# A change to a kernel

A Trainium2 kernel in Tile. Each change is traced through the code before it is run; then its result is given, and at the end why.

## The reference

~~~python
import numpy as np
import jax
import jax.numpy as jnp
def _softmax(x, axis=-1):
    return jax.nn.softmax(x, axis=axis)
def _gelu(x):
    return jax.nn.gelu(x, approximate=True)
def _silu(x):
    return jax.nn.silu(x)
def _sigmoid(x):
    return jax.nn.sigmoid(x)
def _layernorm(x, axis=-1, eps=1e-05):
    m = jnp.mean(x, axis=axis, keepdims=True)
    v = jnp.var(x, axis=axis, keepdims=True)
    return (x - m) / jnp.sqrt(v + eps)
def _scatter_add(tgt, idx, src, axis=0):
    return tgt.at[idx].add(src)
def _segment_sum(src, seg, n):
    return jax.ops.segment_sum(src, seg, n)
kernel_name = 'mk_sandwich_d1_jaxref_r4_83e46d'
def setup_inputs(seed: int=0):
    np.random.seed(seed)
    _w = jnp.asarray
    def _L0_attn_setup():
        import jax, jax.numpy as jnp
        import numpy as np
        D_MODEL = 256
        NUM_HEADS = 16
        HEAD_DIM = D_MODEL // NUM_HEADS
        key = jax.random.key(seed)
        ks = jax.random.split(key, 5)
        B, S = (1, 1024)
        scale = 0.02
        return {'x': jax.random.normal(ks[0], (B, S, D_MODEL), dtype=jnp.float32), 'w_q': jax.random.normal(ks[1], (D_MODEL, D_MODEL), dtype=jnp.float32) * scale, 'w_k': jax.random.normal(ks[2], (D_MODEL, D_MODEL), dtype=jnp.float32) * scale, 'w_v': jax.random.normal(ks[3], (D_MODEL, D_MODEL), dtype=jnp.float32) * scale, 'w_o': jax.random.normal(ks[4], (D_MODEL, D_MODEL), dtype=jnp.float32) * scale}
    _L0_attn_in = _L0_attn_setup()
    def _L0_ffn_setup():
        import jax, jax.numpy as jnp
        import numpy as np
        DIM = 256
        def _reference_tuple_inner(x, W_r, W_k, W_v, mu_r, mu_k):
            B, T, C = x.shape
            x_prev = jnp.concatenate([jnp.zeros((B, 1, C), x.dtype), x[:, :-1, :]], axis=1)
            xr = mu_r * x + (1.0 - mu_r) * x_prev
            xk = mu_k * x + (1.0 - mu_k) * x_prev
            r = jax.nn.sigmoid(jnp.einsum('btc,dc->btd', xr, W_r))
            k = jnp.einsum('btc,dc->btd', xk, W_k)
            k_act = jnp.square(jax.nn.relu(k))
            out = r * jnp.einsum('btc,dc->btd', k_act, W_v)
            new_state = x[:, -1, :]
            return (out, new_state)
        key = jax.random.key(seed)
        ks = jax.random.split(key, 6)
        B, T, C = (8, 512, DIM)
        x = jax.random.normal(ks[0], (B, T, C), dtype=jnp.float32)
        s = 1.0 / np.sqrt(C)
        W_r = jax.random.uniform(ks[1], (C, C), jnp.float32, -s, s)
        W_k = jax.random.uniform(ks[2], (C, C), jnp.float32, -s, s)
        W_v = jax.random.uniform(ks[3], (C, C), jnp.float32, -s, s)
        mu_r = jax.random.uniform(ks[4], (C,), jnp.float32)
        mu_k = jax.random.uniform(ks[5], (C,), jnp.float32)
        return {'x': x, 'W_r': W_r, 'W_k': W_k, 'W_v': W_v, 'mu_r': mu_r, 'mu_k': mu_k}
    _L0_ffn_in = _L0_ffn_setup()
    _d = {'L0_attn_x': _L0_attn_in['x'], 'L0_attn_w_q': _L0_attn_in['w_q'], 'L0_attn_w_k': _L0_attn_in['w_k'], 'L0_attn_w_v': _L0_attn_in['w_v'], 'L0_attn_w_o': _L0_attn_in['w_o'], 'L0_ffn_W_r': _L0_ffn_in['W_r'], 'L0_ffn_W_k': _L0_ffn_in['W_k'], 'L0_ffn_W_v': _L0_ffn_in['W_v'], 'L0_ffn_mu_r': _L0_ffn_in['mu_r'], 'L0_ffn_mu_k': _L0_ffn_in['mu_k']}
    _x0 = _d['L0_attn_x']
    _d['L0_attn_x'] = jax.random.normal(jax.random.fold_in(jax.random.key(seed), 1), (8, 1024, 256), dtype=_x0.dtype)
    del _x0
    return _d
def reference(L0_attn_x, L0_attn_w_q, L0_attn_w_k, L0_attn_w_v, L0_attn_w_o, L0_ffn_W_r, L0_ffn_W_k, L0_ffn_W_v, L0_ffn_mu_r, L0_ffn_mu_k):
    def _L0_attn_ref(x, w_q, w_k, w_v, w_o):
        import jax, jax.numpy as jnp
        import numpy as np
        D_MODEL = 256
        NUM_HEADS = 16
        HEAD_DIM = D_MODEL // NUM_HEADS
        B, S, _ = x.shape
        q = x @ w_q.T
        k = x @ w_k.T
        v = x @ w_v.T
        q = q.reshape(B, S, NUM_HEADS, HEAD_DIM)
        k = k.reshape(B, S, NUM_HEADS, HEAD_DIM)
        v = v.reshape(B, S, NUM_HEADS, HEAD_DIM)
        scale = HEAD_DIM ** (-0.5)
        scores = jnp.einsum('bqhd,bkhd->bhqk', q, k) * scale
        weights = jax.nn.softmax(scores, axis=-1)
        out = jnp.einsum('bhqk,bkhd->bqhd', weights, v)
        concat = out.reshape(B, S, D_MODEL)
        return concat @ w_o.T
    def _L0_ffn_ref(x, W_r, W_k, W_v, mu_r, mu_k):
        import jax, jax.numpy as jnp
        import numpy as np
        DIM = 256
        def _reference_tuple_inner(x, W_r, W_k, W_v, mu_r, mu_k):
            B, T, C = x.shape
            x_prev = jnp.concatenate([jnp.zeros((B, 1, C), x.dtype), x[:, :-1, :]], axis=1)
            xr = mu_r * x + (1.0 - mu_r) * x_prev
            xk = mu_k * x + (1.0 - mu_k) * x_prev
            r = jax.nn.sigmoid(jnp.einsum('btc,dc->btd', xr, W_r))
            k = jnp.einsum('btc,dc->btd', xk, W_k)
            k_act = jnp.square(jax.nn.relu(k))
            out = r * jnp.einsum('btc,dc->btd', k_act, W_v)
            new_state = x[:, -1, :]
            return (out, new_state)
        return _reference_tuple_inner(x, W_r, W_k, W_v, mu_r, mu_k)[0]
    x = L0_attn_x
    x = x + _layernorm(_L0_attn_ref(_layernorm(x, axis=-1), L0_attn_w_q, L0_attn_w_k, L0_attn_w_v, L0_attn_w_o), axis=-1)
    x = x + _layernorm(_L0_ffn_ref(_layernorm(x, axis=-1), L0_ffn_W_r, L0_ffn_W_k, L0_ffn_W_v, L0_ffn_mu_r, L0_ffn_mu_k), axis=-1)
    return x
_drawn_inputs = setup_inputs
def setup_inputs(seed=0):
    import zlib
    import numpy as np
    out = dict(_drawn_inputs(seed))
    spreads = {}
    factors = {}
    for name, (base, spread) in spreads.items():
        noise = np.random.default_rng([zlib.crc32(name.encode()), seed]).standard_normal(out[name].shape)
        drawn = base * np.exp(spread * noise) if base else spread * noise
        out[name] = jnp.asarray(drawn.astype(out[name].dtype))
    for name, factor in factors.items():
        out[name] = (out[name] * factor).astype(out[name].dtype)
    return out
~~~

## The kernel

This version passes the check below.

~~~python
from collections import deque
from contextlib import ExitStack
import concourse.bass as bass
import concourse.tile as tile
from concourse import mybir
from concourse.masks import make_block_diagonal, make_identity
from concourse._compat import with_exitstack
F32 = mybir.dt.float32
F32R = mybir.dt.float32r
BF16 = mybir.dt.bfloat16
I32 = mybir.dt.int32
AF = mybir.ActivationFunctionType
ALU = mybir.AluOpType
AX = mybir.AxisListType
PSUM = bass.MemoryType.PSUM
DRAM = bass.MemoryType.DRAM
PE = mybir.EngineType.PE
EPS = 1e-5
BOUND_FREE = 30.0
BOUND_LIMIT = 49.0
TINY = 1e-37
QPIECE = (0, 0, 1, 0, 2, 1)
KPIECE = (0, 1, 0, 2, 0, 1)
WQ, WK, WV, WO, WR, WKF, WVF = range(7)
@with_exitstack
def tile_sandwich(
    ctx: ExitStack,
    tc: tile.TileContext,
    x: bass.AP,
    wT: bass.AP,
    mu: bass.AP,
    out: bass.AP,
):
    nc = tc.nc
    B, T, D = x.shape
    P = 128
    H, HD = 16, 16
    NKT = T // P
    NQH = T // 512
    NC = 2
    HC = H // NC
    CORE = H * HD // NC
    cpool = ctx.enter_context(tc.tile_pool(name="cpool", bufs=1))
    dpool = ctx.enter_context(tc.tile_pool(name="dpool", bufs=2, space=DRAM))
    xp = ctx.enter_context(tc.tile_pool(name="xp", bufs=1))
    t4 = ctx.enter_context(tc.tile_pool(name="t4", bufs=6))
    t2 = ctx.enter_context(tc.tile_pool(name="t2", bufs=2))
    pp = ctx.enter_context(tc.tile_pool(name="pp", bufs=5))
    sm = ctx.enter_context(tc.tile_pool(name="sm", bufs=4))
    ps_s = ctx.enter_context(tc.tile_pool(name="ps_s", bufs=3, space=PSUM))
    ps_u = ctx.enter_context(tc.tile_pool(name="ps_u", bufs=1, space=PSUM))
    ps_d = ctx.enter_context(tc.tile_pool(name="ps_d", bufs=1, space=PSUM))
    ident = cpool.tile([P, P], F32, name="ident")
    make_identity(nc, ident)
    bdiag = cpool.tile([P, P], F32, name="bdiag")
    make_block_diagonal(nc, bdiag, HD)
    npow = cpool.tile([P, 4], F32, name="npow")
    nc.gpsimd.memset(npow, -0.5)
    ppow = cpool.tile([P, 8], F32, name="ppow")
    nc.gpsimd.memset(ppow, 0.5)
    mu_sb = cpool.tile([P, 2, 2], F32, name="mu_sb")
    nc.sync.dma_start(mu_sb, mu)
    QS = [cpool.tile([97, HC, 512], BF16, name=f"qs{i}") for i in range(3)]
    KS = [cpool.tile([97, HC, T], BF16, name=f"ks{c}") for c in range(NC)]
    V = [cpool.tile([P, NKT, H, 32], F32, name=f"v{i}") for i in range(2)]
    for qs in QS:
        nc.gpsimd.memset(qs[96:97], 1.0)
    wh = cpool.tile([P, 7, 2, D], F32R, name="wh")
    wl = cpool.tile([P, 7, 2, D], F32R, name="wl")
    flag = cpool.tile([P, 1], I32, name="flag")
    def dense_ps(name):
        return ps_d.tile([P, 512], F32, tag="d", name=name)
    def rows(t, b, lo, n):
        return t[bass.ds(b, 1), lo : lo + n, :].rearrange(
            "o (t p) d -> p (o t) d", p=P
        )
    def load_x(b, half, name):
        t = xp.tile([P, 4, D], F32, tag="x", name=name)
        nc.sync.dma_start(
            t, rows(x, b, half * 512, 512)
        )
        return t
    def row_stats(src, n, eps, name):
        st = sm.tile([P, n, 6], F32, tag="st", name=f"st_{name}")
        mv = sm.tile([P, n, 2], F32, tag="mv", name=f"mv_{name}")
        for i in range(n):
            nc.vector.bn_stats(st[:, i, :], src(i))
        for i in range(n):
            nc.vector.bn_aggr(mv[:, i, :], st[:, i, :])
        ve = sm.tile([P, n, 1], F32, tag="ve", name=f"ve_{name}")
        nc.vector.tensor_scalar(ve, mv[:, :, 1:2], eps, None, op0=ALU.add)
        rs = sm.tile([P, n, 1], F32, tag="rs", name=f"rs_{name}")
        nc.gpsimd.tensor_tensor(
            rs, ve, npow[:, 0:n].rearrange("p (n o) -> p n o", o=1), op=ALU.pow
        )
        return mv, rs
    def normalise(dst, src, mv, rs, i):
        nc.vector.tensor_scalar(
            dst, src, mv[:, i, 0:1], rs[:, i, 0:1], op0=ALU.subtract, op1=ALU.mult
        )
    def mm3(ps, ah, al, bh, bl):
        prods = [(ah, bh), (ah, bl), (al, bh)]
        n = 0
        for a, b_ in prods:
            for cc in range(2):
                nc.tensor.matmul(ps, a(cc), b_(cc), start=(n == 0), stop=(n == 5))
                n += 1
    def pre_half(b, half, dst, vt, nm):
        st = {}
        def load():
            xt = load_x(b, half, f"x_{nm}")
            mv, rs = row_stats(lambda i: xt[:, i, :], 4, EPS, f"a{nm}")
            for i in range(4):
                normalise(xt[:, i, :], xt[:, i, :], mv, rs, i)
            st["x"] = xt
        def transp(cc):
            if cc == 0:
                load()
                st["h"] = t4.tile([P, 2, 512], F32R, tag="t4", name=f"n1h_{nm}")
                st["l"] = t4.tile([P, 2, 512], F32R, tag="t4", name=f"n1l_{nm}")
            ps = dense_ps(f"tp_{nm}_{cc}")
            for i in range(4):
                nc.tensor.transpose(
                    ps[:, i * P : i * P + P], st["x"][:, i, cc * P : cc * P + P], ident
                )
            nc.scalar.copy(st["h"][:, cc, :], ps)
            nc.vector.tensor_sub(st["l"][:, cc, :], ps, st["h"][:, cc, :].bitcast(F32))
        def qk(which, c):
            w = WQ if which == 0 else WK
            ps = dense_ps(f"qk_{nm}_{which}{c}")
            sl = slice(c * P, c * P + P)
            mm3(
                ps,
                lambda cc: wh[:, w, cc, sl],
                lambda cc: wl[:, w, cc, sl],
                lambda cc: st["h"][:, cc, :],
                lambda cc: st["l"][:, cc, :],
            )
            pc = t2.tile([P, 3, 512], BF16, tag="pc", name=f"pc_{nm}_{which}{c}")
            nc.scalar.copy(pc[:, 0, :], ps)
            r = t2.tile([P, 512], F32, tag="r", name=f"r_{nm}_{which}{c}")
            nc.vector.tensor_sub(r, ps, pc[:, 0, :])
            nc.vector.tensor_copy(pc[:, 1, :], r)
            nc.gpsimd.tensor_sub(pc[:, 2, :], r, pc[:, 1, :])
            nc.sync.dma_start(dst[which][c][:, :, half * 512 : half * 512 + 512], pc)
        def vv(pr):
            ps = dense_ps(f"v_{nm}_{pr}")
            for i in range(2):
                tt = 2 * pr + i
                sl = slice(tt * P, tt * P + P)
                mm3(
                    ps[:, i * D : i * D + D],
                    lambda cc: st["h"][:, cc, sl],
                    lambda cc: st["l"][:, cc, sl],
                    lambda cc: wh[:, WV, cc, :],
                    lambda cc: wl[:, WV, cc, :],
                )
            kt = half * 4 + 2 * pr
            nc.vector.tensor_copy(
                vt[:, kt : kt + 2, :, 0:HD].rearrange("p k h d -> p (k h) d"),
                ps.rearrange("p (n d) -> p n d", d=HD),
            )
        jobs = [lambda cc=cc: transp(cc) for cc in range(2)]
        for c in range(NC):
            jobs += [lambda c=c: qk(1, c), lambda c=c: qk(0, c)]
        jobs += [lambda pr=pr: vv(pr) for pr in range(2)]
        return jobs
    def load_k(dst, c, halves=(slice(0, 1024),)):
        for sl in halves:
            for j in range(6):
                nc.sync.dma_start(
                    KS[c][16 * j : 16 * j + 16, :, sl],
                    dst[1][c][:, KPIECE[j], sl].rearrange("(h d) t -> d h t", d=HD),
                )
    def load_q(dst, c, qh, slot):
        for j in range(6):
            nc.sync.dma_start(
                QS[slot][16 * j : 16 * j + 16, :, :],
                dst[0][c][:, QPIECE[j], qh * 512 : qh * 512 + 512].rearrange(
                    "(h d) t -> d h t", d=HD
                ),
            )
    def piece_dram(nm):
        return [
            [
                dpool.tile([P, 3, T], BF16, tag=f"pd{w}{c}", name=f"pd_{nm}_{w}{c}")
                for c in range(NC)
            ]
            for w in range(2)
        ]
    def evacuate_u(u, ud, hg, nm):
        ub = t2.tile([P, 512], F32, tag="ub", name=f"ub_{nm}")
        nc.vector.tensor_copy(ub, u)
        nc.sync.dma_start(ud[hg], ub)
    def post_half(b, half, ud, prev_last, nm):
        st = {}
        def combine():
            udr = ud.rearrange("g (j r) t -> (g j) r t", r=32)
            ls = sm.tile([P, 64], F32, tag="ls", name=f"ls_{nm}")
            nc.sync.dma_start(
                ls, udr[:, 16, :].rearrange("h (a t) -> h a t", t=64)
            )
            uc = t4.tile([P, 2, 512], F32, tag="t4", name=f"uc_{nm}")
            for c in range(NC):
                nc.sync.dma_start(
                    uc[:, c, :],
                    udr[c * HC : c * HC + HC, 0:HD, :],
                )
            nc.vector.tensor_scalar(ls, ls, TINY, None, op0=ALU.max)
            nc.vector.reciprocal(ls, ls)
            rd = dpool.tile([H, 512], F32, tag="rd", name=f"rd_{nm}")
            nc.sync.dma_start(rd.rearrange("h (a t) -> h a t", t=64), ls)
            lb = t4.tile([P, 2, 512], F32, tag="t4", name=f"lb_{nm}")
            for c in range(NC):
                nc.sync.dma_start(
                    lb[:, c, :],
                    rd[c * HC : c * HC + HC, :]
                    .rearrange("h (o t) -> h o t", o=1)
                    .to_broadcast([HC, HD, 512]),
                )
            nc.gpsimd.tensor_mul(uc, uc, lb)
            ah = t4.tile([P, 2, 512], F32R, tag="t4", name=f"ah_{nm}")
            al = t4.tile([P, 2, 512], F32R, tag="t4", name=f"al_{nm}")
            nc.scalar.copy(ah, uc)
            nc.gpsimd.tensor_sub(al, uc, ah.bitcast(F32))
            st["ah"], st["al"] = ah, al
            xt = xp.tile([P, 4, D], F32, tag="x1", bufs=2, name=f"x1_{nm}")
            nc.sync.dma_start(
                xt,
                rows(x, b, half * 512, 512),
            )
            st["x"] = xt
            st["n2"] = t4.tile([P, 4, D], F32, tag="t4", name=f"n2_{nm}")
        def oproj(pr):
            if pr == 0:
                combine()
            ps = dense_ps(f"o_{nm}_{pr}")
            for i in range(2):
                tt = 2 * pr + i
                sl = slice(tt * P, tt * P + P)
                mm3(
                    ps[:, i * D : i * D + D],
                    lambda cc: st["ah"][:, cc, sl],
                    lambda cc: st["al"][:, cc, sl],
                    lambda cc: wh[:, WO, cc, :],
                    lambda cc: wl[:, WO, cc, :],
                )
            y = t2.tile([P, 2, D], F32, tag="y", name=f"y_{nm}_{pr}")
            nc.scalar.copy(y, ps.rearrange("p (n d) -> p n d", d=D))
            mv, rs = row_stats(lambda i: y[:, i, :], 2, EPS, f"b{nm}{pr}")
            for i in range(2):
                normalise(y[:, i, :], y[:, i, :], mv, rs, i)
            x1 = st["x"][:, 2 * pr : 2 * pr + 2, :]
            nc.gpsimd.tensor_add(x1, x1, y)
            mv, rs = row_stats(lambda i: x1[:, i, :], 2, EPS, f"c{nm}{pr}")
            for i in range(2):
                normalise(st["n2"][:, 2 * pr + i, :], x1[:, i, :], mv, rs, i)
        def transp(cc):
            if cc == 0:
                st["nt"] = t4.tile([P, 2, 513], F32, tag="nt", bufs=1, name=f"nt_{nm}")
                st["dl"] = t4.tile([P, 2, 512], F32, tag="t4", name=f"dl_{nm}")
                for f in range(2):
                    st["h", f] = t4.tile([P, 2, 512], F32R, tag="t4", name=f"mh_{nm}_{f}")
                    st["l", f] = t4.tile([P, 2, 512], F32R, tag="t4", name=f"ml_{nm}_{f}")
                if half == 0:
                    nc.gpsimd.memset(st["nt"][:, :, 0:1], 0.0)
                else:
                    nc.gpsimd.tensor_copy(st["nt"][:, :, 0:1], prev_last)
            ps = dense_ps(f"t2_{nm}_{cc}")
            for i in range(4):
                nc.tensor.transpose(
                    ps[:, i * P : i * P + P], st["n2"][:, i, cc * P : cc * P + P], ident
                )
            nt = st["nt"][:, cc, :]
            nc.scalar.copy(nt[:, 1:513], ps)
            if half == 0:
                nc.gpsimd.tensor_copy(prev_last[:, cc, :], nt[:, 512:513])
            dl = st["dl"][:, cc, :]
            nc.gpsimd.tensor_sub(dl, nt[:, 1:513], nt[:, 0:512])
            for f in range(2):
                mx = t2.tile([P, 512], F32, tag="mx", name=f"mx_{nm}_{cc}{f}")
                nc.vector.scalar_tensor_tensor(
                    mx, dl, mu_sb[:, f, cc : cc + 1], nt[:, 0:512], op0=ALU.mult, op1=ALU.add
                )
                nc.scalar.copy(st["h", f][:, cc, :], mx)
                nc.gpsimd.tensor_sub(
                    st["l", f][:, cc, :], mx, st["h", f][:, cc, :].bitcast(F32)
                )
        def rproj(pr):
            ps = dense_ps(f"r_{nm}_{pr}")
            for i in range(2):
                tt = 2 * pr + i
                sl = slice(tt * P, tt * P + P)
                mm3(
                    ps[:, i * D : i * D + D],
                    lambda cc: st["h", 0][:, cc, sl],
                    lambda cc: st["l", 0][:, cc, sl],
                    lambda cc: wh[:, WR, cc, :],
                    lambda cc: wl[:, WR, cc, :],
                )
            th = t2.tile([P, 512], F32, tag="th", bufs=2, name=f"th_{nm}_{pr}")
            nc.scalar.activation(th, ps, AF.Tanh, scale=0.5)
            st["th", pr] = th
        def kproj(dc):
            if dc == 0:
                st["kh"] = t4.tile([P, 2, 512], F32R, tag="t4", name=f"kh_{nm}")
                st["kl"] = t4.tile([P, 2, 512], F32R, tag="t4", name=f"kl_{nm}")
            ps = dense_ps(f"k_{nm}_{dc}")
            sl = slice(dc * P, dc * P + P)
            mm3(
                ps,
                lambda cc: wh[:, WKF, cc, sl],
                lambda cc: wl[:, WKF, cc, sl],
                lambda cc: st["h", 1][:, cc, :],
                lambda cc: st["l", 1][:, cc, :],
            )
            rl = t2.tile([P, 512], F32, tag="mx", name=f"rl_{nm}_{dc}")
            nc.scalar.activation(rl, ps, AF.Relu)
            kk = t2.tile([P, 512], F32, tag="r", name=f"kk_{nm}_{dc}")
            nc.gpsimd.tensor_mul(kk, rl, rl)
            nc.vector.tensor_copy(st["kh"][:, dc, :], kk)
            nc.vector.tensor_sub(
                st["kl"][:, dc, :], kk, st["kh"][:, dc, :].bitcast(F32)
            )
        def vproj(pr):
            ps = dense_ps(f"f_{nm}_{pr}")
            for i in range(2):
                tt = 2 * pr + i
                sl = slice(tt * P, tt * P + P)
                mm3(
                    ps[:, i * D : i * D + D],
                    lambda cc: st["kh"][:, cc, sl],
                    lambda cc: st["kl"][:, cc, sl],
                    lambda cc: wh[:, WVF, cc, :],
                    lambda cc: wl[:, WVF, cc, :],
                )
            f2 = t2.tile([P, 2, D], F32, tag="y", name=f"f2_{nm}_{pr}")
            nc.vector.scalar_tensor_tensor(
                f2.rearrange("p n d -> p (n d)"),
                st["th", pr],
                1.0,
                ps,
                op0=ALU.add,
                op1=ALU.mult,
            )
            mv, rs = row_stats(lambda i: f2[:, i, :], 2, 4.0 * EPS, f"d{nm}{pr}")
            for i in range(2):
                normalise(f2[:, i, :], f2[:, i, :], mv, rs, i)
            x1 = st["x"][:, 2 * pr : 2 * pr + 2, :]
            nc.gpsimd.tensor_add(x1, x1, f2)
            lo = half * 512 + pr * 256
            nc.sync.dma_start(
                rows(out, b, lo, 256), x1
            )
        jobs = []
        for fn in (oproj, transp, rproj, kproj, vproj):
            jobs += [lambda fn=fn, i=i: fn(i) for i in range(2)]
        return jobs
    def weights():
        for m in (WK, WQ, WV, WO, WR, WKF, WVF):
            s = t2.tile([P, 2, D], F32, tag="y", name=f"ws_{m}")
            nc.sync.dma_start(s, wT[:, m])
            nc.scalar.copy(wh[:, m], s)
            nc.vector.tensor_sub(wl[:, m], s, wh[:, m].bitcast(F32))
    def shift_rows():
        ok = sm.tile([P, NC, 8], F32, tag="ok", bufs=1, name="ok")
        for c in range(NC):
            sl = slice(c * P, c * P + P)
            g = []
            for m in (WQ, WK):
                gp = dense_ps(f"g_{c}_{m}")
                mm3(
                    gp[:, 0:P],
                    lambda cc: wh[:, m, cc, sl],
                    lambda cc: wl[:, m, cc, sl],
                    lambda cc: wh[:, m, cc, sl],
                    lambda cc: wl[:, m, cc, sl],
                )
                gs = t2.tile([P, P], F32, tag="r", name=f"gs_{c}_{m}")
                nc.vector.tensor_copy(gs, gp[:, 0:P])
                g.append(gs)
            nc.vector.tensor_mul(g[0], g[0], bdiag)
            nc.vector.tensor_mul(g[0], g[0], g[1])
            rs = sm.tile([P, 1], F32, tag="rsum", name=f"rsum_{c}")
            nc.vector.tensor_reduce(rs, g[0], axis=AX.X, op=ALU.add)
            rs32 = t2.tile([P, 32], F32, tag="mx", name=f"rs32_{c}")
            nc.vector.tensor_copy(rs32, rs.to_broadcast([P, 32]))
            hp = dense_ps(f"hp_{c}")
            nc.tensor.matmul(
                hp[96:128, 0:8],
                rs32,
                bdiag.rearrange("p (h d) -> p h d", d=HD)[:, :, 0],
                start=True,
                stop=True,
                tile_position=(0, 96),
            )
            fs = sm.tile([P, 8], F32, tag="fs", name=f"fs_{c}")
            nc.vector.tensor_copy(fs[96:97], hp[96:97, 0:8])
            nc.gpsimd.tensor_tensor(fs[96:97], fs[96:97], ppow[96:97], op=ALU.pow)
            nc.vector.tensor_scalar(
                ok[96:97, c, :], fs[96:97], BOUND_LIMIT / 64.0, None, op0=ALU.is_le
            )
            nc.vector.tensor_scalar(
                fs[96:97], fs[96:97], -256.0, 4.0 * BOUND_FREE, op0=ALU.mult, op1=ALU.add
            )
            nc.vector.tensor_scalar(fs[96:97], fs[96:97], 0.0, None, op0=ALU.min)
            nc.vector.tensor_copy(
                KS[c][96:97, :, :],
                fs[96:97].rearrange("p (h o) -> p h o", o=1).to_broadcast([1, HC, T]),
            )
        om = sm.tile([P, 1], F32, tag="om", bufs=1, name="om")
        nc.vector.tensor_reduce(
            om[96:97], ok[96:97].rearrange("p c h -> p (c h)"), axis=AX.X, op=ALU.min
        )
        nc.vector.tensor_scalar(
            om[96:97], om[96:97], -1.0, 1.0, op0=ALU.mult, op1=ALU.add
        )
        nc.vector.tensor_copy(flag[96:97], om[96:97])
    for vt in V:
        nc.gpsimd.memset(
            vt.rearrange("p k h r -> p (k h) r")[:, :, HD:32], 1.0
        )
    with tc.manual_schedule(engines={PE}):
        weights()
        pd = piece_dram("0")
        for half in range(2):
            for i, j in enumerate(pre_half(0, half, pd, V[0], f"0{half}")):
                j()
                if half == 0 and i == 3:
                    shift_rows()
        two = (slice(0, 512), slice(512, 1024))
        load_k(pd, 0, two)
        load_q(pd, 0, 0, 0)
        load_q(pd, 0, 1, 1)
        load_k(pd, 1)
        LAG = 1
        step = 0
        pend = deque()
        queue = deque()
        def run_av():
            fn = pend.popleft()
            fn()
        def unit(b, c, qh, g, slot, ud, hook):
            ctxu = {}
            for kt in range(NKT):
                pts = []
                for pr in range(2):
                    s = ps_s.tile([P, 1024], F32, tag="s", name=f"s_{b}{c}{qh}{g}{kt}{pr}")
                    for i in range(2):
                        hl = 4 * g + 2 * pr + i
                        nc.tensor.matmul(
                            s[:, i * 512 : i * 512 + 512],
                            KS[c][:, hl, kt * P : kt * P + P],
                            QS[slot][:, hl, :],
                            start=True,
                            stop=True,
                        )
                    pt = pp.tile([P, 1024], F32, tag="p", name=f"p_{b}{c}{qh}{g}{kt}{pr}")
                    nc.scalar.activation(pt, s, AF.Exp, scale=0.25)
                    pts.append(pt)
                def av(kt=kt, pts=pts):
                    if kt == 0:
                        ctxu["u"] = ps_u.tile([P, 512], F32, tag="u", name=f"u_{b}{c}{qh}{g}")
                    u = ctxu["u"]
                    for j in range(4):
                        nc.tensor.matmul(
                            u[32 * j : 32 * j + 32, :],
                            V[b % 2][:, kt, c * HC + 4 * g + j, :],
                            pts[j // 2][:, (j % 2) * 512 : (j % 2) * 512 + 512],
                            start=(kt == 0),
                            stop=(kt == NKT - 1),
                            tile_position=(0, 32 * j),
                        )
                    if kt == NKT - 1:
                        evacuate_u(u, ud, 2 * c + g, f"{b}{c}{qh}{g}")
                pend.append(av)
                while len(pend) > LAG:
                    run_av()
                hook()
        prev_last = [
            sm.tile([P, 2, 1], F32, tag="pl", bufs=2, name=f"pl_{i}") for i in range(2)
        ]
        posts = []
        uds = {}
        for b in range(B):
            for qh in range(NQH):
                uds[b, qh] = dpool.tile([4, P, 512], F32, tag="ud", bufs=4, name=f"ud_{b}{qh}")
            last = b == B - 1
            if last:
                units = [(c, qh, g) for qh in range(NQH) for c in range(NC) for g in range(2)]
            else:
                units = [(c, qh, g) for c in range(NC) for qh in range(NQH) for g in range(2)]
            pre = []
            if not last:
                pdn = piece_dram(f"{b + 1}")
                for half in range(2):
                    pre += pre_half(b + 1, half, pdn, V[(b + 1) % 2], f"{b + 1}{half}")
            post = []
            if b > 0:
                for half in range(2):
                    post += post_half(
                        b - 1, half, uds[b - 1, half], prev_last[(b - 1) % 2], f"{b - 1}{half}"
                    )
            merged = []
            i = j = 0
            while i < len(pre) or j < len(post):
                if i < len(pre):
                    merged.append(pre[i])
                    i += 1
                if j < len(post):
                    merged.append(post[j])
                    j += 1
            queue = deque(merged)
            total = len(merged)
            st = {"n": 0, "done": 0}
            span = 30 if last else 56
            def hook():
                st["n"] += 1
                want = min(total, (st["n"] * total + span - 1) // span)
                while st["done"] < want:
                    queue.popleft()()
                    st["done"] += 1
            for ui, (c, qh, g) in enumerate(units):
                if last and ui == 5:
                    q7 = post_half(b, 0, uds[b, 0], prev_last[b % 2], f"{b}0")
                    queue = deque(q7)
                    total, span = len(q7), 22
                    st["n"] = st["done"] = 0
                if not last and b > 0 and ui == 0:
                    load_k(pd, 1)
                if ui % 2 == 0:
                    pi = ui // 2
                    if pi < 2:
                        c2, q2, _ = units[ui + 4]
                        load_q(pd, c2, q2, (4 * b + pi + 2) % 3)
                unit(b, c, qh, g, (4 * b + ui // 2) % 3, uds[b, qh], hook)
                if not last and ui == 6:
                    load_q(pdn, 0, 0, (4 * b + 4) % 3)
                if not last and ui == 7:
                    load_k(pdn, 0)
                    c2, q2 = (0, 1) if b + 1 < B - 1 else (1, 0)
                    load_q(pdn, c2, q2, (4 * b + 5) % 3)
            if not last:
                pd = pdn
                if b + 1 == B - 1:
                    load_k(pd, 1)
        while pend:
            run_av()
        for j in post_half(B - 1, 1, uds[B - 1, 1], prev_last[(B - 1) % 2], f"{B - 1}1"):
            j()
    def general_unit(c, qh, g, slot, ud):
        u = ps_u.tile([P, 512], F32, tag="u", name="gu")
        for j in range(4):
            hl = 4 * g + j
            for qt in range(4):
                s = ps_s.tile([P, 1024], F32, tag="s", name="gs")
                for i in range(2):
                    nc.tensor.matmul(
                        s[:, i * 512 : i * 512 + 512],
                        QS[slot][0:96, hl, qt * P : qt * P + P],
                        KS[c][0:96, hl, i * 512 : i * 512 + 512],
                        start=True,
                        stop=True,
                    )
                nm = sm.tile([P, 1], F32, tag="gm", name="gm")
                nc.vector.tensor_reduce(nm, s, axis=AX.X, op=ALU.max)
                nc.vector.tensor_scalar(nm, nm, -0.25, None, op0=ALU.mult)
                pt = pp.tile([P, 1024], F32, tag="p", name="gp")
                nc.scalar.activation(pt, s, AF.Exp, scale=0.25, bias=nm)
                pT = pp.tile([P, 1024], F32, tag="p", name="gpt")
                for i in range(2):
                    ps = dense_ps("gt")
                    for k in range(4):
                        nc.tensor.transpose(
                            ps[:, k * P : k * P + P],
                            pt[:, i * 512 + k * P : i * 512 + k * P + P],
                            ident,
                        )
                    nc.vector.tensor_copy(pT[:, i * 512 : i * 512 + 512], ps)
                for kt in range(NKT):
                    nc.tensor.matmul(
                        u[32 * j : 32 * j + 32, qt * P : qt * P + P],
                        V[0][:, kt, c * HC + hl, :],
                        pT[:, kt * P : kt * P + P],
                        start=(kt == 0),
                        stop=(kt == NKT - 1),
                        tile_position=(0, 32 * j),
                    )
        evacuate_u(u, ud, 2 * c + g, "g")
    bad = nc.values_load(flag[96:97, 0:1], min_val=0, max_val=1)
    with tc.If(bad != 0):
        with tc.For_i(0, B, 1) as b:
            pdg = piece_dram("g")
            for half in range(2):
                for j in pre_half(b, half, pdg, V[0], f"g{half}"):
                    j()
            udg = [
                dpool.tile([4, P, 512], F32, tag="ud", bufs=4, name=f"ud_g{i}")
                for i in range(NQH)
            ]
            for c in range(NC):
                load_k(pdg, c)
                for qh in range(NQH):
                    load_q(pdg, c, qh, qh)
                    for g in range(2):
                        general_unit(c, qh, g, qh, udg[qh])
            plg = sm.tile([P, 2, 1], F32, tag="pl", bufs=2, name="pl_g")
            for qh in range(NQH):
                for j in post_half(b, qh, udg[qh], plg, f"g{qh}"):
                    j()
_INS = ["x", "wT", "mu"]
_OUTS = [((8, 1024, 256), "float32")]
def kernel(**inputs):
    import numpy as np
    import concourse.bacc as _bacc
    import concourse.tile as _tile
    from concourse import mybir as _mybir
    from concourse.bass_utils import run_bass_kernel_spmd as _run
    names = ["attn_w_q", "attn_w_k", "attn_w_v", "attn_w_o", "ffn_W_r", "ffn_W_k", "ffn_W_v"]
    ws = np.stack([np.asarray(inputs["L0_" + n]).T for n in names])
    wT = np.ascontiguousarray(ws.reshape(7, 2, 128, 256).transpose(2, 0, 1, 3))
    ms = np.stack([np.asarray(inputs["L0_ffn_mu_r"]), np.asarray(inputs["L0_ffn_mu_k"])])
    mu = np.ascontiguousarray(ms.reshape(2, 2, 128).transpose(2, 0, 1))
    data = {"x": np.ascontiguousarray(inputs["L0_attn_x"]), "wT": wT, "mu": mu}
    nc = _bacc.Bacc("TRN2", target_bir_lowering=False, num_devices=1)
    arrays, args = {}, []
    for name in _INS:
        a = data[name]
        arrays[f"in_{name}_dram"] = a
        args.append(nc.dram_tensor(f"in_{name}_dram", a.shape, _mybir.dt.from_np(a.dtype), kind="ExternalInput").ap())
    for i, (shape, dtype) in enumerate(_OUTS):
        dt = _mybir.dt.from_np(np.dtype(dtype))
        args.append(nc.dram_tensor(f"out_{i}_dram", shape, dt, kind="ExternalOutput").ap())
    with _tile.TileContext(nc) as tc:
        tile_sandwich(tc, *args)
    r = _run(nc, [arrays], core_ids=[0])
    return r.results[0]["out_0_dram"]
~~~

## The check

Each version is built for the chip and then run in the instruction-level simulator with its race detector on. The run must end, and the outputs must be finite and agree with the reference within bounds. A version can fail by a data race, a semaphore race, a deadlock, NaN or inf, wrong values, a read of memory that it has not written, or a refusal by the build. The simulator fills memory that was never written with NaN and refuses most reads of bytes that still belong to an earlier tile. Tile gives a tile its slot at its first write; tiles of one tag take their slots in the order in which the code first writes them, while other ready work may be reordered; a deadlock over slots is found when the kernel is built.

## Change 1, to the kernel above

~~~diff
--- before.py
+++ after.py
@@ -62,13 +62,18 @@
     nc.sync.dma_start(mu_sb, mu)
     QS = [cpool.tile([97, HC, 512], BF16, name=f"qs{i}") for i in range(3)]
     KS = [cpool.tile([97, HC, T], BF16, name=f"ks{c}") for c in range(NC)]
-    V = [cpool.tile([P, NKT, H, 32], F32, name=f"v{i}") for i in range(2)]
+    VW = HD + 1
+    V = [cpool.tile([P, NKT, H * VW + HD], F32, name=f"v{i}") for i in range(2)]
     for qs in QS:
         nc.gpsimd.memset(qs[96:97], 1.0)
     wh = cpool.tile([P, 7, 2, D], F32R, name="wh")
     wl = cpool.tile([P, 7, 2, D], F32R, name="wl")
     flag = cpool.tile([P, 1], I32, name="flag")
+    print("FREE", tile.free_sbuf_bytes_per_partition(tc))
+    wide = {"on": True}
     def dense_ps(name):
+        if wide["on"]:
+            return ps_s.tile([P, 1024], F32, tag="s", name=name)[:, 0:512]
         return ps_d.tile([P, 512], F32, tag="d", name=name)
     def rows(t, b, lo, n):
         return t[bass.ds(b, 1), lo : lo + n, :].rearrange(
@@ -115,9 +120,8 @@
             st["x"] = xt
         def transp(cc):
             if cc == 0:
-                load()
-                st["h"] = t4.tile([P, 2, 512], F32R, tag="t4", name=f"n1h_{nm}")
-                st["l"] = t4.tile([P, 2, 512], F32R, tag="t4", name=f"n1l_{nm}")
+                st["h"] = t4.tile([P, 2, 512], F32R, tag="n1", bufs=4, name=f"n1h_{nm}")
+                st["l"] = t4.tile([P, 2, 512], F32R, tag="n1", bufs=4, name=f"n1l_{nm}")
             ps = dense_ps(f"tp_{nm}_{cc}")
             for i in range(4):
                 nc.tensor.transpose(
@@ -157,13 +161,17 @@
                 )
             kt = half * 4 + 2 * pr
             nc.vector.tensor_copy(
-                vt[:, kt : kt + 2, :, 0:HD].rearrange("p k h d -> p (k h) d"),
-                ps.rearrange("p (n d) -> p n d", d=HD),
-            )
-        jobs = [lambda cc=cc: transp(cc) for cc in range(2)]
-        for c in range(NC):
-            jobs += [lambda c=c: qk(1, c), lambda c=c: qk(0, c)]
-        jobs += [lambda pr=pr: vv(pr) for pr in range(2)]
+                vt[:, kt : kt + 2, 0 : H * VW].rearrange("p k (h d) -> p k h d", d=VW)[
+                    :, :, :, 0:HD
+                ],
+                ps.rearrange("p (k h d) -> p k h d", k=2, d=HD),
+            )
+        jobs = {"prep": load}
+        for i in range(2):
+            jobs["t", i] = lambda i=i: transp(i)
+            jobs["k", i] = lambda i=i: qk(1, i)
+            jobs["q", i] = lambda i=i: qk(0, i)
+            jobs["v", i] = lambda i=i: vv(i)
         return jobs
     def load_k(dst, c, halves=(slice(0, 1024),)):
         for sl in halves:
@@ -180,6 +188,8 @@
                     "(h d) t -> d h t", d=HD
                 ),
             )
+    def v_and_ones(vt, kt, h):
+        return vt[:, kt, h * VW : h * VW + 32]
     def piece_dram(nm):
         return [
             [
@@ -232,8 +242,6 @@
             st["x"] = xt
             st["n2"] = t4.tile([P, 4, D], F32, tag="t4", name=f"n2_{nm}")
         def oproj(pr):
-            if pr == 0:
-                combine()
             ps = dense_ps(f"o_{nm}_{pr}")
             for i in range(2):
                 tt = 2 * pr + i
@@ -352,12 +360,10 @@
             nc.sync.dma_start(
                 rows(out, b, lo, 256), x1
             )
-        jobs = []
-        for fn in (oproj, transp, rproj, kproj, vproj):
-            jobs += [lambda fn=fn, i=i: fn(i) for i in range(2)]
-        return jobs
-    def weights():
-        for m in (WK, WQ, WV, WO, WR, WKF, WVF):
+        jobs = [lambda fn=fn, i=i: fn(i) for fn in (oproj, transp, rproj, kproj, vproj) for i in range(2)]
+        return [combine] + jobs
+    def weights(*ms):
+        for m in ms:
             s = t2.tile([P, 2, D], F32, tag="y", name=f"ws_{m}")
             nc.sync.dma_start(s, wT[:, m])
             nc.scalar.copy(wh[:, m], s)
@@ -405,8 +411,14 @@
             )
             nc.vector.tensor_scalar(fs[96:97], fs[96:97], 0.0, None, op0=ALU.min)
             nc.vector.tensor_copy(
-                KS[c][96:97, :, :],
-                fs[96:97].rearrange("p (h o) -> p h o", o=1).to_broadcast([1, HC, T]),
+                KS[c][96:97, :, 0:P],
+                fs[96:97].rearrange("p (h o) -> p h o", o=1).to_broadcast([1, HC, P]),
+            )
+            nc.vector.tensor_copy(
+                KS[c][96:97, :, P:T].rearrange("p h (r t) -> p h r t", t=P),
+                KS[c][96:97, :, 0:P]
+                .rearrange("p h (r t) -> p h r t", t=P)
+                .to_broadcast([1, HC, T // P - 1, P]),
             )
         om = sm.tile([P, 1], F32, tag="om", bufs=1, name="om")
         nc.vector.tensor_reduce(
@@ -417,137 +429,156 @@
         )
         nc.vector.tensor_copy(flag[96:97], om[96:97])
     for vt in V:
+        nc.gpsimd.memset(vt[:, :, H * VW :], 0.0)
         nc.gpsimd.memset(
-            vt.rearrange("p k h r -> p (k h) r")[:, :, HD:32], 1.0
+            vt[:, :, 0 : H * VW].rearrange("p k (h d) -> p k h d", d=VW)[:, :, :, HD:VW], 1.0
         )
+    def attention(b, c, qh, g, slot, ud, pend, hook):
+        acc = {}
+        for kt in range(NKT):
+            pts = []
+            for pr in range(2):
+                s = ps_s.tile([P, 1024], F32, tag="s", name=f"s_{b}{c}{qh}{g}{kt}{pr}")
+                for i in range(2):
+                    hl = 4 * g + 2 * pr + i
+                    nc.tensor.matmul(
+                        s[:, i * 512 : i * 512 + 512],
+                        KS[c][:, hl, kt * P : kt * P + P],
+                        QS[slot][:, hl, :],
+                        start=True,
+                        stop=True,
+                    )
+                pt = pp.tile([P, 1024], F32, tag="p", name=f"p_{b}{c}{qh}{g}{kt}{pr}")
+                nc.scalar.activation(pt, s, AF.Exp, scale=0.25)
+                pts.append(pt)
+            def av(kt=kt, pts=pts):
+                if kt == 0:
+                    acc["u"] = ps_u.tile([P, 512], F32, tag="u", name=f"u_{b}{c}{qh}{g}")
+                u = acc["u"]
+                for j in range(4):
+                    nc.tensor.matmul(
+                        u[32 * j : 32 * j + 32, :],
+                        v_and_ones(V[b % 2], kt, c * HC + 4 * g + j),
+                        pts[j // 2][:, (j % 2) * 512 : (j % 2) * 512 + 512],
+                        start=(kt == 0),
+                        stop=(kt == NKT - 1),
+                        tile_position=(0, 32 * j),
+                    )
+                if kt == NKT - 1:
+                    evacuate_u(u, ud, 2 * c + g, f"{b}{c}{qh}{g}")
+            pend.append(av)
+            hook()
+    def units_of(b):
+        if b == B - 1:
+            return [(c, qh, g) for qh in range(NQH) for c in range(NC) for g in range(2)]
+        return [(c, qh, g) for c in range(NC) for qh in range(NQH) for g in range(2)]
+    STEPS = 8 * NKT
+    UNIT = NKT
+    pds, pres, uds, pls, agenda = {}, {}, {}, {}, []
+    def at(step, fn):
+        agenda.append((step, len(agenda), fn))
+    def start_pre(b):
+        pds[b] = piece_dram(f"{b}")
+        pres[b] = [pre_half(b, h, pds[b], V[b % 2], f"{b}{h}") for h in range(2)]
+    def plan_pre(b, first, gap):
+        order = ["t0", "t1", "k0", "q0", "k1", "q1", "v0", "v1"]
+        for half in range(2):
+            for i, o in enumerate(order):
+                t = first + gap * (8 * half + i)
+                if i == 0:
+                    if half == 0:
+                        at(t - 4.5, lambda: start_pre(b))
+                    at(t - 4, lambda half=half: pres[b][half]["prep"]())
+                at(t, lambda half=half, o=o: pres[b][half][o[0], int(o[1])]())
+    def plan_post(b, half, first, gap, lead=7):
+        box = []
+        def begin():
+            if half == 0:
+                pls[b] = sm.tile([P, 2, 1], F32, tag="pl", bufs=2, name=f"pl_{b}")
+            box.extend(post_half(b, half, uds[b, half], pls[b], f"{b}{half}"))
+            box[0]()
+        at(first - lead, begin)
+        for i in range(10):
+            at(first + gap * i, lambda i=i: box[1 + i]())
+    halves = (slice(0, 512), slice(512, 1024))
     with tc.manual_schedule(engines={PE}):
-        weights()
-        pd = piece_dram("0")
-        for half in range(2):
-            for i, j in enumerate(pre_half(0, half, pd, V[0], f"0{half}")):
-                j()
-                if half == 0 and i == 3:
-                    shift_rows()
-        two = (slice(0, 512), slice(512, 1024))
-        load_k(pd, 0, two)
-        load_q(pd, 0, 0, 0)
-        load_q(pd, 0, 1, 1)
-        load_k(pd, 1)
+        start_pre(0)
+        weights(WK, WQ)
+        p0 = pres[0]
+        p0[0]["prep"]()
+        p0[0]["t", 0]()
+        p0[0]["t", 1]()
+        p0[0]["k", 0]()
+        p0[0]["q", 0]()
+        p0[1]["prep"]()
+        shift_rows()
+        p0[1]["t", 0]()
+        p0[1]["t", 1]()
+        p0[1]["k", 0]()
+        load_k(pds[0], 0, halves)
+        load_q(pds[0], 0, 0, 0)
+        weights(WV)
+        p0[0]["v", 0]()
+        p0[0]["v", 1]()
+        at(0, p0[1]["v", 0])
+        at(1, p0[1]["v", 1])
+        at(2, p0[1]["q", 0])
+        at(2.5, lambda: load_q(pds[0], 0, 1, 1))
+        at(2.6, lambda: weights(WO, WR, WKF, WVF))
+        for i, (hf, w) in enumerate(((0, "k"), (1, "k"), (0, "q"), (1, "q"))):
+            at(4 + 2 * i, p0[hf][w, 1])
+        at(9, lambda: load_k(pds[0], 1))
+        for b in range(B):
+            t0 = STEPS * b
+            if b > 0:
+                at(t0 - 9, lambda b=b: load_k(pds[b], 0))
+                at(t0 - 0.5, lambda b=b: load_k(pds[b], 1))
+            for pi in range(4):
+                n = 4 * b + pi
+                if n >= 2:
+                    c, qh, _ = units_of(b)[2 * pi]
+                    at(
+                        2 * UNIT * (n - 2) + 1,
+                        lambda b=b, c=c, qh=qh, n=n: load_q(pds[b], c, qh, n % 3),
+                    )
+            if b + 1 < B:
+                if b == 0:
+                    plan_pre(1, 16, 2.4)
+                else:
+                    plan_pre(b + 1, t0 + 2, 3.3)
+            if b < B - 2:
+                plan_post(b, 0, t0 + 57, 3.1)
+                plan_post(b, 1, t0 + STEPS + 25, 3.1)
+            elif b == B - 2:
+                plan_post(b, 0, t0 + 57, 2.2)
+                plan_post(b, 1, t0 + STEPS + 15, 2.4)
+            else:
+                plan_post(b, 0, t0 + 41, 2.2)
+        agenda.sort(key=lambda e: (e[0], e[1]))
+        agenda_q = deque(agenda)
+        wide["on"] = False
         LAG = 1
-        step = 0
         pend = deque()
-        queue = deque()
-        def run_av():
-            fn = pend.popleft()
-            fn()
-        def unit(b, c, qh, g, slot, ud, hook):
-            ctxu = {}
-            for kt in range(NKT):
-                pts = []
-                for pr in range(2):
-                    s = ps_s.tile([P, 1024], F32, tag="s", name=f"s_{b}{c}{qh}{g}{kt}{pr}")
-                    for i in range(2):
-                        hl = 4 * g + 2 * pr + i
-                        nc.tensor.matmul(
-                            s[:, i * 512 : i * 512 + 512],
-                            KS[c][:, hl, kt * P : kt * P + P],
-                            QS[slot][:, hl, :],
-                            start=True,
-                            stop=True,
-                        )
-                    pt = pp.tile([P, 1024], F32, tag="p", name=f"p_{b}{c}{qh}{g}{kt}{pr}")
-                    nc.scalar.activation(pt, s, AF.Exp, scale=0.25)
-                    pts.append(pt)
-                def av(kt=kt, pts=pts):
-                    if kt == 0:
-                        ctxu["u"] = ps_u.tile([P, 512], F32, tag="u", name=f"u_{b}{c}{qh}{g}")
-                    u = ctxu["u"]
-                    for j in range(4):
-                        nc.tensor.matmul(
-                            u[32 * j : 32 * j + 32, :],
-                            V[b % 2][:, kt, c * HC + 4 * g + j, :],
-                            pts[j // 2][:, (j % 2) * 512 : (j % 2) * 512 + 512],
-                            start=(kt == 0),
-                            stop=(kt == NKT - 1),
-                            tile_position=(0, 32 * j),
-                        )
-                    if kt == NKT - 1:
-                        evacuate_u(u, ud, 2 * c + g, f"{b}{c}{qh}{g}")
-                pend.append(av)
-                while len(pend) > LAG:
-                    run_av()
-                hook()
-        prev_last = [
-            sm.tile([P, 2, 1], F32, tag="pl", bufs=2, name=f"pl_{i}") for i in range(2)
-        ]
-        posts = []
-        uds = {}
+        clock = {"n": 0}
+        def hook():
+            while agenda_q and agenda_q[0][0] <= clock["n"]:
+                agenda_q.popleft()[2]()
+            while len(pend) > LAG:
+                pend.popleft()()
+            clock["n"] += 1
         for b in range(B):
             for qh in range(NQH):
                 uds[b, qh] = dpool.tile([4, P, 512], F32, tag="ud", bufs=4, name=f"ud_{b}{qh}")
-            last = b == B - 1
-            if last:
-                units = [(c, qh, g) for qh in range(NQH) for c in range(NC) for g in range(2)]
-            else:
-                units = [(c, qh, g) for c in range(NC) for qh in range(NQH) for g in range(2)]
-            pre = []
-            if not last:
-                pdn = piece_dram(f"{b + 1}")
-                for half in range(2):
-                    pre += pre_half(b + 1, half, pdn, V[(b + 1) % 2], f"{b + 1}{half}")
-            post = []
-            if b > 0:
-                for half in range(2):
-                    post += post_half(
-                        b - 1, half, uds[b - 1, half], prev_last[(b - 1) % 2], f"{b - 1}{half}"
-                    )
-            merged = []
-            i = j = 0
-            while i < len(pre) or j < len(post):
-                if i < len(pre):
-                    merged.append(pre[i])
-                    i += 1
-                if j < len(post):
-                    merged.append(post[j])
-                    j += 1
-            queue = deque(merged)
-            total = len(merged)
-            st = {"n": 0, "done": 0}
-            span = 30 if last else 56
-            def hook():
-                st["n"] += 1
-                want = min(total, (st["n"] * total + span - 1) // span)
-                while st["done"] < want:
-                    queue.popleft()()
-                    st["done"] += 1
-            for ui, (c, qh, g) in enumerate(units):
-                if last and ui == 5:
-                    q7 = post_half(b, 0, uds[b, 0], prev_last[b % 2], f"{b}0")
-                    queue = deque(q7)
-                    total, span = len(q7), 22
-                    st["n"] = st["done"] = 0
-                if not last and b > 0 and ui == 0:
-                    load_k(pd, 1)
-                if ui % 2 == 0:
-                    pi = ui // 2
-                    if pi < 2:
-                        c2, q2, _ = units[ui + 4]
-                        load_q(pd, c2, q2, (4 * b + pi + 2) % 3)
-                unit(b, c, qh, g, (4 * b + ui // 2) % 3, uds[b, qh], hook)
-                if not last and ui == 6:
-                    load_q(pdn, 0, 0, (4 * b + 4) % 3)
-                if not last and ui == 7:
-                    load_k(pdn, 0)
-                    c2, q2 = (0, 1) if b + 1 < B - 1 else (1, 0)
-                    load_q(pdn, c2, q2, (4 * b + 5) % 3)
-            if not last:
-                pd = pdn
-                if b + 1 == B - 1:
-                    load_k(pd, 1)
+            for ui, (c, qh, g) in enumerate(units_of(b)):
+                attention(b, c, qh, g, (4 * b + ui // 2) % 3, uds[b, qh], pend, hook)
+        while agenda_q:
+            agenda_q.popleft()[2]()
         while pend:
-            run_av()
-        for j in post_half(B - 1, 1, uds[B - 1, 1], prev_last[(B - 1) % 2], f"{B - 1}1"):
+            pend.popleft()()
+        wide["on"] = True
+        for j in post_half(B - 1, 1, uds[B - 1, 1], pls[B - 1], f"{B - 1}1"):
             j()
+        wide["on"] = False
     def general_unit(c, qh, g, slot, ud):
         u = ps_u.tile([P, 512], F32, tag="u", name="gu")
         for j in range(4):
@@ -580,7 +611,7 @@
                 for kt in range(NKT):
                     nc.tensor.matmul(
                         u[32 * j : 32 * j + 32, qt * P : qt * P + P],
-                        V[0][:, kt, c * HC + hl, :],
+                        v_and_ones(V[0], kt, c * HC + hl),
                         pT[:, kt * P : kt * P + P],
                         start=(kt == 0),
                         stop=(kt == NKT - 1),
@@ -592,7 +623,7 @@
         with tc.For_i(0, B, 1) as b:
             pdg = piece_dram("g")
             for half in range(2):
-                for j in pre_half(b, half, pdg, V[0], f"g{half}"):
+                for j in pre_half(b, half, pdg, V[0], f"g{half}").values():
                     j()
             udg = [
                 dpool.tile([4, P, 512], F32, tag="ud", bufs=4, name=f"ud_g{i}")
~~~

### Trace

1. The hunks, in order.
- `V` becomes `[P, NKT, H * VW + HD]`, 288 columns, in `cpool`. A `print` of free bytes appears. `dense_ps` uses `ps_s` tag "s" while `wide["on"]` is true.
- `pre_half` moves n1h/n1l to tag "n1" (bufs=4), splits off `load`, writes V at stride 17 and returns a dictionary.
- `v_and_ones` gives a 32-column window. `combine` becomes its own first job. `weights(*ms)` takes a list.
- `shift_rows` fills KS row 96 in two copies. V gets a zero tail and ones at stride 17.
- `attention`, `at`, `plan_pre` and `plan_post` replace the unit loop by a step agenda for pieces, Q and K loads and post jobs.
- `general_unit` and the `For_i` path use the new helpers.

2. SBUF, in bytes per partition, small tiles rounded to 32.
- cpool: 1024 (ident, bdiag) + 128 (npow, ppow, mu, flag) + 24576 (QS) + 32768 (KS) + 18432 (V) + 28672 (wh, wl) = 105600.
- xp: 4096 + 8192 = 12288. t4: 24576 + 4128 (nt) + 16384 (n1) = 45088.
- t2: 6144 + 5 × 4096 = 26624. pp: 20480.
- sm: 384 + 128 + 128 + 128 + 1024 + 64 + 128 + 128 + 32 + 64 + 128 = 2336.
- The sum is 212416, against 208 KiB = 212992, the usable figure in the Trainium skill's "SBUF — State Buffer". It fits by a few hundred bytes, though that page calls the figure approximate.

3. PSUM. Tag "s" has 3 slots of 4096 bytes, so 6 banks, with u and d one bank each: 8. A wide dense tile still uses only columns 0:512, one bank. The space is unchanged.

4. V windows. Head 15 starts at 255 and ends at 287, inside 288. Are all 32 columns written? Columns 17h..17h+15 come from `vv`, 17h+16 from the ones memset and 272..287 from the zero memset. For head 0 the window also takes head 1's values. These fall in u rows 17..31, which `combine` never reads, since it takes rows 0:16 and row 16. The `vv` source has shape (128, 2, 16, 16), as does the destination view. This closes.

5. KS row 96. The first copy writes 0:128. The second reads it and writes 128:1024 as 7 repeats, through views of [1, 8, 7, 128]. Source and destination do not overlap, and the second copy follows the first through a tracked dependency.

6. V order for batch 0. `v` of half 0 is issued before the agenda, and half 1's jobs come at steps 0 and 1. The first `av` to need kt=4 is appended after step 3, so the write comes first. For batch 1, `plan_pre(1, 16, 2.4)` ends at 16 + 36 = 52, before 64.

7. Q slots. `load_q` of pair n runs at step 16(n-2)+1 into slot n % 3. Pair n-3 used that slot during steps 16(n-3)..16(n-2)-1, so its readers are already traced. The overwrite is ordered for n=3 (step 17, slot 0), a middle n=16 (step 225) and the last n=31 (step 465).

8. Are the pieces written before each Q load?
- b ≥ 1, first pair: the load is at 64b-31, which is 33 after the previous batch's start. q0 of half 0 is due at +11.9 (batch 1: 23.2).
- Second pair, at +49: q0 of half 1 is due at 2 + 3.3 × 11 = 38.3 (batch 1: 42.4). For the last batch the pair is (c=1, qh=0), and q1 of half 0 is due at +18.5.
- Third and fourth pairs load after all pieces of that batch.

9. The same question for batch 0. Pairs n=0 and n=1 are skipped by `if n >= 2`. Pair 0 is loaded in the prologue after `p0[0]["q", 0]()`, and pair 1 at 2.5 after `p0[1]["q", 0]` at 2. Now n=2: pi=2 and `units_of(0)[4]`. The list runs c outermost, so index 4 is (1, 0, 0), giving c=1, qh=0. The time is 2 × 8 × (2-2) + 1 = 1. So at step 1 the agenda calls `load_q(pds[0], 1, 0, 2)`, which reads `dst[0][1][:, QPIECE[j], 0:512]`, the DRAM tile pd_0_01.

10. Who writes pd_0_01? Only `qk(0, 1)`, through `nc.sync.dma_start(dst[which][c][...], pc)`. The prologue runs `["k", 0]` and `["q", 0]`, both c=0. The remaining jobs come from `at(4 + 2 * i, p0[hf][w, 1])` over `(0,"k"), (1,"k"), (0,"q"), (1,"q")`, at steps 4, 6, 8 and 10. So q of c=1, half 0, is traced at step 8.
The sort is by step, and `hook` pops every entry with step ≤ clock. At clock 1 the load is popped seven steps before its producer. Dependencies follow traced accesses, so no edge makes this read follow the later write; at most the write waits for the read. No generic write to this tile exists earlier.

11. Could a later load restore the slot? Slot 2 is next loaded for n=5 at step 49. Pair 2 computes at steps 32..47 from the data fetched at step 1. The six piece loads therefore all take unwritten bytes on every schedule.

12. K for batch 0, c=1: its pieces are at steps 4 and 6, and `load_k(pds[0], 1)` is at 9. For b ≥ 1, c=0 K loads at t0-9, after k0 of half 1 (index 10, previous start + 35). KS[0]'s last use by scores of a non-last batch is before step +32. KS[1] reloads at t0-0.5, popped at clock t0 after the final c=1 scores. Those hold.

13. Post slots. For b = B-2 the next post begins at relative step 72 while `kproj(1)` is at 72.4. Live t4 tiles are h1, l1, kh and kl, so uc and lb fit in the 6 slots. ah takes lb's slot, and al then waits for `kproj(1)`, which needs no new t4 slot and is earlier in PE order than `oproj`. No cycle appears.

14. Weighing. The space margin is thin but closes on the sum. The early read in steps 9 and 10 is certain and independent of schedule: a DRAM tile is read before its only writer is traced. It should be met as a read of never-written memory, whether at build or when the DMA runs. NaN in the scores would be only a downstream effect.

Verdict before the run: it reads memory that it has not written, or goes out of bounds (chance of passing: 4 in 100).

### Result

The version produced NaN or inf.

~~~text
NonfiniteError: pd_0_01_121 has 65536 nan elements, 100%
~~~

## Trying a fix

Steps 9 and 10 found this: `pd_0_01` is `dst[0][1]`, and 65536 is 128 × 512, all of one piece's slice. The load must follow step 8. The same slip: `.values()` runs `k0` before `t1` writes its half of `n1h` and `n1l`.

~~~diff
--- before.py
+++ after.py
@@ -170,4 +170,5 @@
         for i in range(2):
             jobs["t", i] = lambda i=i: transp(i)
+        for i in range(2):
             jobs["k", i] = lambda i=i: qk(1, i)
             jobs["q", i] = lambda i=i: qk(0, i)
@@ -539,5 +540,5 @@
                     c, qh, _ = units_of(b)[2 * pi]
                     at(
-                        2 * UNIT * (n - 2) + 1,
+                        max(2 * UNIT * (n - 2) + 1, 8.5),
                         lambda b=b, c=c, qh=qh, n=n: load_q(pds[b], c, qh, n % 3),
                     )
~~~

Pair 2's load is popped at clock 9, after its producer at 8 and well before its scores at 32; pair 3 keeps step 17. The dictionary now gives both transposes before any projection, and the agenda picks by key, so it is unaffected. No tile is added, so the space totals stay. The remaining risk is a value fault further on that the early NaN hid; the other agenda times appear ordered. Chance of passing: 88 in 100.

The patched version passed the check.

The run confirms that pair 2's load at 8.5, behind its producer, removes the NaN; the patched version was not run on a chip. This cures the fault and gives up only that load's head start from step 1. The general path's reordering restores both transposes before the first projection, as the code requires, but no run tested that hunk alone, so it is not proven.

## Why change 1 failed

Tile orders accesses as they are traced, so a read traced before its tile's writer gets no edge to wait on.

Before the change every `pre_half` job of batch 0 ran before its units, so the same `load_q` found written data.

A chip would be harmed too: by the code's order, slot 2 would be filled with whatever the DRAM tile held before, and steps 32 to 47 would use it (not run).

The trace in hindsight. Steps 9 and 10 decided it.

Step 14 is off on the report: it expected "a read of never-written memory", with NaN in the scores "only a downstream effect". The message reports NaN already in the DRAM tile, at the read the trace named. Its "whether at build" alternative did not happen.

Step 12 is false for batch 1: "index 10, previous start + 35" holds for b ≥ 2. `plan_pre(1, 16, 2.4)` gives 16 + 24 = 40, still before the K load at 55.

The trace named no second fault, though step 1 noted that `pre_half` now returns a dictionary. Its order put `k0`, `q0` and `v0` before `t1`, and the `For_i` path runs the jobs in that order. No message reported this; it is read from the code.

The pass of the patched version settles, for the simulator, the V windows and the row-96 copies; that the tiles fit in SBUF (not the exact 212416-byte sum) and the t4 slots were already settled when change 1 was built.

To carry over. When straight-line producer jobs are moved onto a step agenda, tabulate for every batch, the first and last included, the step of each `load_q` or `load_k` against the step of the job that writes its DRAM tile. A formula that holds for later batches can place the first load ahead of its writer. Where another path walks the same jobs with `.values()`, check the dictionary's order as well.
